# A change to a kernel

A Trainium2 kernel in Tile for eight cores. Each change is traced through the code before it is run; then its result is given, and at the end why.

## The inputs

From the reference program:

~~~python
kernel_name = 'mk_metaformer_d1_conv_nhwc512_r4_fe1062'
_drawn_inputs = setup_float32
def setup_float32(seed: int=0):
    np.random.seed(seed)
    _w = jnp.asarray
    def _rec_inputs():
        import jax
        import jax.numpy as jnp
        _gk = jax.random.key(0)
        x = -0.000125 + 0.9999 * jax.random.normal(jax.random.fold_in(_gk, 1), (16, 16, 16, 128), jnp.float32)
        return x
    x = _rec_inputs()
    def _L0_conv_setup():
        import jax, jax.numpy as jnp
        import numpy as np
        B, H, W, C = (16, 16, 16, 128)
        DIM, VDIM = (64, 64)
        key = jax.random.key(0)
        ks = jax.random.split(key, 5)
        s = 0.02
        return {'x': jax.random.normal(ks[0], (B, H, W, C), jnp.float32), 'Wq': jax.random.normal(ks[1], (C, DIM), jnp.float32) * s, 'bq': jnp.zeros((DIM,), jnp.float32), 'Wk': jax.random.normal(ks[2], (C, VDIM), jnp.float32) * s, 'bk': jnp.zeros((VDIM,), jnp.float32), 'Wv': jax.random.normal(ks[3], (C, VDIM), jnp.float32) * s, 'bv': jnp.zeros((VDIM,), jnp.float32), 'Wr': jax.random.normal(ks[4], (DIM, C), jnp.float32) * s, 'br': jnp.zeros((C,), jnp.float32)}
    _L0_conv_all = _L0_conv_setup()
    _L0_conv_in = {k: v for k, v in _L0_conv_all.items() if k in ('Wq', 'bq', 'Wk', 'bk', 'Wv', 'bv', 'Wr', 'br')}
    del _L0_conv_all
    def _L0_ffn_setup():
        import jax, jax.numpy as jnp
        import numpy as np
        NUM_EXPERTS = 8
        TOP_K = 2
        key = jax.random.key(0)
        ks = jax.random.split(key, 6)
        B, S, D, F, E = (2, 512, 128, 384, NUM_EXPERTS)
        scale = 0.02
        return {'x': jax.random.normal(ks[0], (B, S, D), dtype=jnp.float32), 'Wg': jax.random.normal(ks[1], (D, E), dtype=jnp.float32) * scale, 'W1': jax.random.normal(ks[2], (E, D, F), dtype=jnp.float32) * scale, 'W2': jax.random.normal(ks[3], (E, F, D), dtype=jnp.float32) * scale, 'W3': jax.random.normal(ks[4], (E, D, F), dtype=jnp.float32) * scale, 'b3': jax.random.normal(ks[5], (E, F), dtype=jnp.float32) * scale}
    _L0_ffn_all = _L0_ffn_setup()
    _L0_ffn_in = {k: v for k, v in _L0_ffn_all.items() if k in ('Wg', 'W1', 'W2', 'W3', 'b3')}
    del _L0_ffn_all
    return {'x': x, 'L0_conv_Wq': _L0_conv_in['Wq'], 'L0_conv_bq': _L0_conv_in['bq'], 'L0_conv_Wk': _L0_conv_in['Wk'], 'L0_conv_bk': _L0_conv_in['bk'], 'L0_conv_Wv': _L0_conv_in['Wv'], 'L0_conv_bv': _L0_conv_in['bv'], 'L0_conv_Wr': _L0_conv_in['Wr'], 'L0_conv_br': _L0_conv_in['br'], 'L0_ffn_Wg': _L0_ffn_in['Wg'], 'L0_ffn_W1': _L0_ffn_in['W1'], 'L0_ffn_W2': _L0_ffn_in['W2'], 'L0_ffn_W3': _L0_ffn_in['W3'], 'L0_ffn_b3': _L0_ffn_in['b3']}
def setup_float32(seed=0):
    import zlib
    import numpy as np
    out = dict(_drawn_inputs(seed))
    spreads = {'L0_conv_bq': (0.0, 0.8),
     'L0_conv_bk': (0.0, 0.8),
     'L0_conv_bv': (0.0, 0.8),
     'L0_conv_br': (0.0, 0.1)}
    factors = {'L0_conv_Wq': 8.0,
     'L0_conv_Wk': 8.0,
     'L0_conv_Wv': 8.0,
     'L0_conv_Wr': 8.0,
     'L0_ffn_Wg': 8.0,
     'L0_ffn_W1': 7.884,
     'L0_ffn_W2': 7.832,
     'L0_ffn_W3': 7.863,
     'L0_ffn_b3': 8.0}
    for name, (base, spread) in spreads.items():
        noise = np.random.default_rng([zlib.crc32(name.encode()), seed]).standard_normal(out[name].shape)
        drawn = base * np.exp(spread * noise) if base else spread * noise
        out[name] = jnp.asarray(drawn.astype(out[name].dtype))
    for name, factor in factors.items():
        out[name] = (out[name] * factor).astype(out[name].dtype)
    return out
def setup_inputs():
    return {k: jnp.asarray(v).astype(jnp.bfloat16) for k, v in setup_float32(0).items()}
~~~

## The kernel

This version passes the check below.

~~~python
import concourse.bass as bass
import concourse.tile as tile
from concourse import mybir
from concourse.masks import make_identity
BF = mybir.dt.bfloat16
F32 = mybir.dt.float32
ALU = mybir.AluOpType
ACTF = mybir.ActivationFunctionType
AX = mybir.AxisListType
NB = 2
TOK = 256
C = 128
DIM = 64
E = 8
F = 384
NF = 3
GC = 144
SENTINEL = 3.0e38
def input_shard_spec():
    return {"x": (("core_a", "core_b", "hbm"), None, None, None)}
def kernel(tc, ins, outs):
    nc = tc.nc
    out = outs[0]
    with (
        tc.sbuf_pool(name="const", bufs=1) as cp,
        tc.sbuf_pool(name="work", bufs=2) as wp,
        tc.sbuf_pool(name="moe", bufs=8) as mp,
        tc.psum_pool(name="acc", bufs=1) as accp,
        tc.psum_pool(name="hg", bufs=2) as hgp,
        tc.psum_pool(name="scr", bufs=1) as scp,
    ):
        x_sb = [cp.tile([128, 2, C], BF, name=f"x{b}") for b in range(NB)]
        wvk = cp.tile([128, 128], BF, name="wvk")
        wq = cp.tile([128, DIM], BF, name="wq")
        rw = cp.tile([DIM, GC], BF, name="rw")
        wg = cp.tile([128, E], BF, name="wg")
        bq = cp.tile([DIM, 1], BF, name="bq")
        br = cp.tile([128, 1], BF, name="br")
        w1 = cp.tile([128, E, F], BF, name="w1")
        w3n = cp.tile([E, F], BF, name="w3n")
        w3p = cp.tile([128, E, F], BF, name="w3p")
        w2 = cp.tile([128, E, NF, C], BF, name="w2")
        def load_x(b):
            nc.sync.dma_start(
                out=x_sb[b][:],
                in_=ins["x"][b].rearrange("h w c -> (h w) c").rearrange("(p j) c -> p j c" if b == 0 else "(j p) c -> p j c", j=2),
            )
        def load_w(dst, src, e0):
            nc.sync.dma_start(out=dst[:, e0:e0 + 4], in_=src[e0:e0 + 4].rearrange("e d f -> d e f"))
        def load_w2(e0):
            nc.sync.dma_start(out=w2[:, e0:e0 + 4, :, :],
                              in_=ins["L0_ffn_W2"][e0:e0 + 4].rearrange("e (p j) d -> p e j d", j=NF))
        load_x(0)
        nc.sync.dma_start(out=wq[:], in_=ins["L0_conv_Wq"][:, :])
        load_x(1)
        nc.sync.dma_start(out=rw[:, 0:128], in_=ins["L0_conv_Wr"][:, :])
        nc.sync.dma_start(out=wg[:], in_=ins["L0_ffn_Wg"][:, :])
        nc.sync.dma_start(out=wvk[:, 0:64], in_=ins["L0_conv_Wk"][:, :])
        nc.sync.dma_start(out=wvk[:, 64:128], in_=ins["L0_conv_Wv"][:, :])
        load_w(w3p, ins["L0_ffn_W3"], 0)
        def load_rest():
            load_w(w1, ins["L0_ffn_W1"], 4)
            load_w2(0)
            load_w2(4)
        def pair(shape, dt, name):
            return [cp.tile(shape, dt, name=f"{name}_{b}") for b in range(NB)]
        warm = cp.tile([1, 8], F32, name="warm")
        ident = cp.tile([128, 128], BF, name="ident")
        zero = cp.tile([128, 256], BF, name="zero")
        nhalf = cp.tile([128, 2], F32, name="nhalf")
        iw = cp.tile([128, 136], BF, name="iw")
        cent = cp.tile([128, 128], BF, name="cent")
        idh = cp.tile([128, 128], BF, name="idh")
        b127 = cp.tile([128, 1], F32, name="b127")
        s127 = cp.tile([128, 1], F32, name="s127")
        top = cp.tile([128, NB, 2, 8], F32, name="top")
        wglo = cp.tile([128, E], BF, name="wglo")
        wrT = cp.tile([128, DIM], BF, name="wrT")
        wqT = cp.tile([DIM, 128], BF, name="wqT")
        wqr = cp.tile([128, GC], BF, name="wqr")
        acc = [accp.tile([128, 2, 136], F32, name=f"acc{b}") for b in range(NB)]
        st = pair([128, 2, 9], F32, "st")
        mv = pair([128, 2, 2], F32, "mv")
        rs = pair([128, 2], F32, "rs")
        xn = pair([128, 2, C], BF, "xn")
        xnT = pair([128, TOK], BF, "xnT")
        xT = pair([128, TOK], BF, "xT")
        nm = pair([128, 1], F32, "nm")
        ex = pair([128, TOK], BF, "ex")
        sm = pair([128, 1], F32, "sm")
        rv = pair([128, 1], F32, "rv")
        kx = pair([128, 2, 64], BF, "kx")
        xq = pair([128, 2, GC], BF, "xq")
        vm = pair([64, TOK], BF, "vm")
        m_sb = pair([64, GC], BF, "m_sb")
        st2 = pair([128, 2, 9], F32, "st2")
        mv2 = pair([128, 2, 2], F32, "mv2")
        rs2 = pair([128, 2], F32, "rs2")
        xt = pair([128, 2, C], BF, "xt")
        xtT = pair([128, 2, 128], BF, "xtT")
        xt1 = pair([128, 2, 128], BF, "xt1")
        lg = pair([128, 2, 8], F32, "lg")
        m8 = pair([128, 2, 8], F32, "m8")
        half = pair([128, 2], F32, "half")
        rep = pair([128, 2, 8], F32, "rep")
        nb = pair([128, 2], F32, "nb")
        nmr = pair([128, 2], F32, "nmr")
        th = pair([128, 2, 8], F32, "th")
        mask = pair([128, 2, 8], F32, "mask")
        cw = pair([128, 2, 8], BF, "cw")
        cT = pair([8, 2, 128], BF, "cT")
        cb = pair([128, E, 2, 128], BF, "cb")
        xC = pair([128, E, 2, 128], BF, "xC")
        P = {}
        small = [nc.vector, nc.gpsimd]
        def scr(b, shape, dt, name):
            return scp.tile(shape, dt, name=name, tag=f"scr{b}")
        def rstd(r, var):
            nc.gpsimd.tensor_tensor(r, var, nhalf[:], op=ALU.pow)
        def set_eps(s, eps):
            nc.vector.memset(s[:, :, 6:8], 0.0)
            nc.vector.memset(s[:, :, 8:9], 128.0 * eps)
        def stats(b):
            for j in range(2):
                nc.vector.bn_stats(out=st[b][:, j, 0:6], in_=x_sb[b][:, j, :])
            for j in range(2):
                nc.vector.bn_aggr(out=mv[b][:, j, :], in_=st[b][:, j, :])
        def x_norm(b, j):
            nc.vector.tensor_scalar(xn[b][:, j, :], x_sb[b][:, j, :], mv[b][:, j, 0:1], rs[b][:, j:j + 1],
                                    op0=ALU.subtract, op1=ALU.mult)
        def x_transpose(b):
            pt = hgp.tile([128, 2, 128], BF, name="pt2", tag="ph")
            for j in range(2):
                nc.tensor.transpose(pt[:, j, :], x_sb[b][:, j, :], ident[:])
            nc.scalar.copy(xT[b][:], pt[:].rearrange("p j t -> p (j t)"))
        def xn_transpose(b):
            pt = P["pt", b] = scr(b, [128, 2, 128], BF, "pt")
            for j in range(2):
                nc.tensor.transpose(pt[:, j, :], xn[b][:, j, :], ident[:])
        def xnT_copy(b):
            nc.vector.tensor_copy(xnT[b][:], P["pt", b][:].rearrange("p j t -> p (j t)"))
        def kv(b):
            pk = P["pk", b] = scr(b, [128, 512], F32, "pk")
            nc.tensor.matmul(pk[:, 0:TOK], lhsT=wvk[:], rhs=xnT[b][:], start=True, stop=True)
        def kv_max(b):
            nc.vector.tensor_reduce(nm[b][:], P["pk", b][:, 0:TOK], axis=AX.X, op=ALU.max, negate=True)
        def kv_exp(b):
            nc.scalar.activation(out=ex[b][:], in_=P["pk", b][:, 0:TOK], func=ACTF.Exp, bias=nm[b][:], scale=1.0, accum_out=sm[b][:])
        def k_transpose(b):
            pt = P["pt3", b] = scr(b, [128, 2, 64], BF, "pt3")
            for j in range(2):
                nc.tensor.transpose(pt[:, j, :], ex[b][0:64, j * 128:(j + 1) * 128], ident[0:64, 0:64])
        def kx_copy(b):
            nc.vector.tensor_copy(kx[b][:], P["pt3", b][:])
        def kv_recip(b):
            nc.vector.reciprocal(rv[b][:], sm[b][:])
        def v_norm(b):
            small[b].tensor_scalar(vm[b][:], ex[b][64:128, :], rv[b][64:128, :], None, op0=ALU.mult)
        def q_mm(b):
            pq = P["pq", b]
            for j in range(2):
                nc.tensor.matmul(pq[:, j, :], lhsT=xnT[b][:, j * 128:(j + 1) * 128], rhs=wqr[:], start=False, stop=True, skip_group_check=True)
        def q_bias(b):
            pq = P["pq", b] = hgp.tile([128, 2, GC], F32, name="pq", tag="ph")
            nc.tensor.matmul(pq[:], lhsT=bq[:].to_broadcast([64, 128]), rhs=rw[:].unsqueeze(1).to_broadcast([64, 2, GC]),
                             start=True, stop=False, skip_group_check=True)
        def m_mm(b):
            pm = P["pm", b] = scr(b, [128, 512], F32, "pm")
            for j in range(2):
                nc.tensor.matmul(pm[0:64, 0:GC], lhsT=kx[b][:, j, :], rhs=xq[b][:, j, :], start=(j == 0), stop=(j == 1))
        def m_scale(b):
            if b == 0:
                nc.vector.tensor_scalar_mul(m_sb[b][:], P["pm", b][0:64, 0:GC], rv[b][0:64, :])
            else:
                nc.scalar.mul(m_sb[b][:], P["pm", b][0:64, 0:GC], rv[b][0:64, :])
        def acc_base(b):
            brb = br[:].to_broadcast([128, 128])
            kw = dict(stop=False, skip_group_check=True)
            nc.tensor.matmul(acc[b][:], lhsT=brb, rhs=iw[:].unsqueeze(1).to_broadcast([128, 2, 136]), start=True, **kw)
            nc.tensor.matmul(acc[b][:, :, 128:136], lhsT=brb, rhs=wglo[:].unsqueeze(1).to_broadcast([128, 2, 8]), start=False, **kw)
            for j in range(2):
                xTj = xT[b][:, j * 128:(j + 1) * 128]
                nc.tensor.matmul(acc[b][:, j, :], lhsT=xTj, rhs=iw[:], start=False, **kw)
                nc.tensor.matmul(acc[b][:, j, 128:136], lhsT=xTj, rhs=wglo[:], start=False, **kw)
        def acc_attn(b):
            for j in range(2):
                vj = vm[b][:, j * 128:(j + 1) * 128]
                nc.tensor.matmul(acc[b][:, j, :], lhsT=vj, rhs=m_sb[b][:, 0:136], start=False, stop=False, skip_group_check=True)
                nc.tensor.matmul(acc[b][:, j, 128:136], lhsT=vj, rhs=m_sb[b][:, 136:144], start=False, stop=True, skip_group_check=True)
        def prep_wg():
            ps = P["g0"] = hgp.tile([128, 512], F32, name="g0", tag="pg")
            nc.tensor.matmul(ps[:, 0:8], lhsT=cent[:], rhs=wg[:], start=True, stop=True)
        def prep_wg_copy():
            nc.vector.tensor_copy(iw[:, 128:136], P["g0"][:, 0:8])
            nc.vector.tensor_sub(wglo[:], P["g0"][:, 0:8], iw[:, 128:136])
        def prep_t():
            ps = hgp.tile([128, 512], BF, name="g2", tag="ph")
            nc.tensor.transpose(ps[0:64, 0:128], wq[:], ident[:])
            nc.scalar.copy(wqT[:], ps[0:64, 0:128])
        def prep_rt():
            ps = hgp.tile([128, 512], BF, name="g1", tag="ph")
            nc.tensor.transpose(ps[:, 0:64], rw[:, 0:128], ident[0:64, 0:64])
            nc.scalar.copy(wrT[:], ps[:, 0:64])
        def prep_rg():
            ps = hgp.tile([128, 512], F32, name="g3", tag="pg")
            nc.tensor.matmul(ps[0:64, 0:8], lhsT=wrT[:], rhs=iw[:, 128:136], start=True, stop=False)
            nc.tensor.matmul(ps[0:64, 0:8], lhsT=wrT[:], rhs=wglo[:], start=False, stop=True)
            P["rg"] = ps
        def prep_rg_copy():
            ps = P["rg"]
            nc.vector.tensor_copy(rw[:, 128:136], ps[0:64, 0:8])
            nc.vector.tensor_sub(rw[:, 136:144], ps[0:64, 0:8], rw[:, 128:136])
        def prep_qr():
            ps = P["qr"] = hgp.tile([128, 512], F32, name="g4", tag="ph")
            nc.tensor.matmul(ps[:, 0:GC], lhsT=wqT[:], rhs=rw[:], start=True, stop=True)
        def prep_qr_copy():
            nc.scalar.copy(wqr[:], P["qr"][:, 0:GC])
        w3neg = tc.dram_tile([E * F], BF, name="w3neg")
        def w3_neg():
            nc.scalar.mul(w3n[:], w3n[:], -1.0)
            nc.sync.dma_start(out=w3neg[:].rearrange("(p f) -> p f", p=E), in_=w3n[:])
            load_w(w3p, ins["L0_ffn_W3"], 4)
            load_w(w1, ins["L0_ffn_W1"], 0)
        def w3_fold(e0):
            n = 4 * F
            nc.gpsimd.dma_start(out=w3p[0:127, e0:e0 + 4, :].rearrange("p e f -> p (e f)"),
                                in_=w3neg[e0 * F:e0 * F + n].rearrange("(o f) -> o f", o=1).to_broadcast([127, n]),
                                accum_op=ALU.add)
        def w3_bias():
            nc.sync.dma_start(out=w3p[127:128, :, :], in_=ins["L0_ffn_b3"].rearrange("e f -> (e f)").rearrange("(o e f) -> o e f", o=1, e=E))
        def pe_keep_busy(n, w=256):
            for _ in range(n):
                nc.tensor.matmul(acc[1][:].rearrange("p j c -> p (j c)")[:, 0:w], lhsT=zero[:, 0:128], rhs=zero[:, 0:w], start=True, stop=True)
        def ln_stats(b):
            for j in range(2):
                nc.vector.bn_stats(out=st2[b][:, j, 0:6], in_=acc[b][:, j, 0:128])
            for j in range(2):
                nc.vector.bn_aggr(out=mv2[b][:, j, :], in_=st2[b][:, j, :])
            rstd(rs2[b][:], mv2[b][:, :, 1])
        def gate_lg(b):
            (nc.vector.tensor_copy if b == 0 else nc.scalar.copy)(lg[b][:], acc[b][:, :, 128:136])
        def gate_top(b):
            for j in range(2):
                nc.vector.max(out=m8[b][:, j, :], in_=lg[b][:, j, :])
            nc.vector.tensor_copy(top[:, b, :, 0:2], m8[b][:, :, 0:2])
            nc.vector.tensor_add(half[b][:], m8[b][:, :, 0], m8[b][:, :, 1])
            for j in range(2):
                nc.vector.match_replace(out=rep[b][:, j, :], in_to_replace=top[:, b, j, :], in_values=lg[b][:, j, :],
                                        imm_value=-SENTINEL)
        def gate_mask(b):
            nc.vector.tensor_tensor(mask[b][:], rep[b][:], lg[b][:], op=ALU.not_equal)
        def gate_bias(b):
            nc.vector.scalar_tensor_tensor(nb[b][:], in0=half[b][:], scalar=-0.5, in1=rs2[b][:], op0=ALU.mult, op1=ALU.mult)
        def ln_apply(b, j):
            nc.vector.tensor_scalar(xt[b][:, j, :], acc[b][:, j, 0:128], mv2[b][:, j, 0:1], rs2[b][:, j:j + 1],
                                    op0=ALU.subtract, op1=ALU.mult)
        def ln_bias(b):
            nc.vector.scalar_tensor_tensor(nmr[b][:], in0=mv2[b][:, :, 0], scalar=-1.0, in1=rs2[b][:], op0=ALU.mult, op1=ALU.mult)
        def ln_apply_act(b, j):
            nc.scalar.activation(out=xt[b][:, j, :], in_=acc[b][:, j, 0:128], func=ACTF.Identity,
                                 scale=rs2[b][:, j:j + 1], bias=nmr[b][:, j:j + 1])
        def xt_transpose_act(b):
            pt = scr(b, [128, 2, 128], BF, "pt4")
            for j in range(2):
                nc.tensor.transpose(pt[:, j, :], xt[b][:, j, :], ident[:])
            nc.scalar.copy(xtT[b][:], pt[:])
            nc.gpsimd.tensor_scalar(xt1[b][:], xtT[b][:], s127[:], b127[:], op0=ALU.mult, op1=ALU.add)
        def gate_tanh(b, js=(0, 1)):
            for j in js:
                nc.scalar.activation(out=th[b][:, j, :], in_=lg[b][:, j, :], func=ACTF.Tanh,
                                     scale=rs2[b][:, j:j + 1], bias=nb[b][:, j:j + 1])
        def xt_transpose(b, j):
            pt = P["pt4", b, j] = hgp.tile([128, 128], BF, name="pt4", tag="pg")
            nc.tensor.transpose(pt[:], xt[b][:, j, :], ident[:])
        def xtT_copy(b, j):
            nc.vector.tensor_copy(xtT[b][:, j, :], P["pt4", b, j][:])
        def xt1_copy(b, j):
            if j == 0:
                nc.scalar.activation(out=xt1[b][:, j, :], in_=P["pt4", b, j][:], func=ACTF.Identity, scale=s127[:], bias=b127[:])
            else:
                nc.gpsimd.tensor_scalar(xt1[b][:, j, :], xtT[b][:, j, :], s127[:], b127[:], op0=ALU.mult, op1=ALU.add)
        def gate_cw(b, j=slice(0, 2)):
            nc.vector.scalar_tensor_tensor(cw[b][:, j, :], in0=th[b][:, j, :], scalar=1.0, in1=mask[b][:, j, :], op0=ALU.add, op1=ALU.mult)
        def gate_cwT(b, js=(0, 1)):
            pt = P["pt5", b] = hgp.tile([128, 2, 128], BF, name="pt5", tag="pg") if b == 0 else scr(1, [128, 2, 128], BF, "pt5")
            for j in js:
                nc.tensor.transpose(pt[0:8, j, :], cw[b][:, j, :], ident[:])
        def gate_cT(b, j):
            if b == 0:
                nc.vector.tensor_scalar_mul(cT[b][:, j, :], P["pt5", b][0:8, j, :], 0.5)
            else:
                nc.scalar.mul(cT[b][:, j, :], P["pt5", b][0:8, j, :], 0.5)
        def bcast_pe(b, j, e0, n, t):
            pb = P["pb", b, j, e0] = scr(t, [128, n, 128], F32, "pb")
            for i in range(n):
                nc.tensor.matmul(pb[:, i, :], lhsT=cw[b][:, j, e0 + i:e0 + i + 1].to_broadcast([128, 128]), rhs=idh[:], start=True, stop=True)
        def xc_dve(b, j, e0, i0, n):
            nc.vector.tensor_mul(xC[b][:, e0 + i0:e0 + i0 + n, j, :], P["pb", b, j, e0][:, i0:i0 + n, :],
                                 xt1[b][:, j:j + 1, :].to_broadcast([128, n, 128]))
        def cb_act(b, j, e0, n):
            nc.scalar.copy(cb[b][:, e0:e0 + n, j, :], P["pb", b, j, e0][:])
        def xc_pool_j(b, j, e0, n):
            for e in range(e0, e0 + n):
                nc.gpsimd.tensor_mul(xC[b][:, e, j, :], xt1[b][:, j, :], cb[b][:, e, j, :])
        def bcast_dma(b, j0, e0):
            for e in range(e0, E):
                nc.sync.dma_start(out=cb[b][:, e, j0:, :], in_=cT[b][e:e + 1, j0:, :].unsqueeze(1).to_broadcast([1, 128, 2 - j0, 128]))
        def xc_pool(b, j0, e0):
            for e in range(e0, E):
                nc.gpsimd.tensor_mul(xC[b][:, e, j0:, :], xt1[b][:, j0:, :], cb[b][:, e, j0:, :])
        NU = E * NF // 4
        NT = 4 * NU
        acts = {}
        def unit(k):
            t, u = divmod(k, NU)
            return t // 2, t % 2, [divmod(4 * u + i, NF) for i in range(4)], u == NU - 1
        def moe_h(k, act=True):
            if k >= NT:
                return
            b, j, ef, _ = unit(k)
            ph = P["h", k] = hgp.tile([128, 4, 128], F32, name="ph", tag="ph")
            for i, (e, f) in enumerate(ef):
                nc.tensor.matmul(ph[:, i, :], lhsT=w1[:, e, f::NF], rhs=xtT[b][:, j, :], start=True, stop=True)
            if act:
                moe_s(k)
        def moe_s(k):
            s = P["s", k] = mp.tile([128, 4, 128], BF, name="s")
            nc.scalar.activation(out=s[:], in_=P["h", k][:], func=ACTF.Silu)
        def moe_g(k, act=True):
            if k >= NT:
                return
            b, j, ef, _ = unit(k)
            P["g", k] = []
            for i0, n, tag in ((0, 4, "pg"),) if k < NT - 1 else ((0, 2, "pg"), (2, 2, "ph")):
                pg = hgp.tile([128, 4, 128], F32, name="pg", tag=tag)
                for i in range(i0, i0 + n):
                    e, f = ef[i]
                    nc.tensor.matmul(pg[:, i, :], lhsT=w3p[:, e, f::NF], rhs=xC[b][:, e, j, :], start=True, stop=True)
                P["g", k].append((i0, n, pg))
            if act:
                moe_act(k)
        def moe_act(k):
            act = P["act", k] = mp.tile([128, 4, 128], BF, name="act")
            for i0, n, pg in P["g", k]:
                nc.vector.tensor_mul(act[:, i0:i0 + n, :], pg[:, i0:i0 + n, :], P["s", k][:, i0:i0 + n, :])
        def moe_o(k):
            if k < 0:
                return
            b, j, ef, last = unit(k)
            act = P["act", k]
            for i, (e, f) in enumerate(ef):
                nc.tensor.matmul(acc[b][:, j, 0:128], lhsT=act[:, i, :], rhs=w2[:, e, f, :],
                                 start=False, stop=(last and i == 3), skip_group_check=True)
        ET = mybir.EngineType
        with tc.manual_schedule(engines={ET.PE, ET.Activation, ET.DVE, ET.Pool, ET.SP}):
            nc.vector.memset(warm[:], 0.0)
            nc.scalar.activation(out=warm[:], in_=warm[:], func=ACTF.Exp)
            nc.vector.memset(zero[:], 0.0)
            nc.vector.memset(nhalf[:], -0.5)
            for b in range(NB):
                set_eps(st[b], 1e-6)
                set_eps(st2[b], 1e-5)
            nc.vector.memset(top[:], SENTINEL)
            make_identity(nc, ident[:])
            nc.gpsimd.dma_start(out=w3n[:], in_=ins["L0_ffn_W3"][:, 127, :])
            nc.gpsimd.dma_start(out=bq[:], in_=ins["L0_conv_bq"][:].rearrange("(p o) -> p o", o=1))
            pe_keep_busy(8)
            stats(0)
            rstd(rs[0][:], mv[0][:, :, 1])
            nc.gpsimd.dma_start(out=br[:], in_=ins["L0_conv_br"][:].rearrange("(p o) -> p o", o=1))
            x_transpose(0)
            nc.vector.tensor_copy(iw[:, 0:128], ident[:])
            nc.vector.tensor_scalar_mul(idh[:], ident[:], 0.5)
            nc.vector.tensor_scalar_add(cent[:], ident[:], -1.0 / 128.0)
            nc.vector.tensor_copy(b127[:], ident[:, 127:128])
            nc.vector.tensor_scalar(s127[:], ident[:, 127:128], -1.0, 1.0, op0=ALU.mult, op1=ALU.add)
            prep_t()
            pe_keep_busy(3)
            stats(1)
            w3_neg()
            x_transpose(1)
            prep_rt()
            prep_wg()
            pe_keep_busy(2)
            pe_keep_busy(1, 128)
            x_norm(0, 0)
            x_norm(0, 1)
            rstd(rs[1][:], mv[1][:, :, 1])
            w3_fold(0)
            w3_fold(4)
            w3_bias()
            load_rest()
            prep_wg_copy()
            xn_transpose(0)
            xnT_copy(0)
            prep_rg()
            prep_rg_copy()
            kv(0)
            pe_keep_busy(1, 128)
            prep_qr()
            pe_keep_busy(2)
            prep_qr_copy()
            q_bias(0)
            kv_max(0)
            kv_exp(0)
            x_norm(1, 0)
            q_mm(0)
            nc.scalar.copy(xq[0][:], P["pq", 0][:])
            k_transpose(0)
            acc_base(0)
            x_norm(1, 1)
            xn_transpose(1)
            nc.scalar.copy(xnT[1][:], P["pt", 1][:].rearrange("p j t -> p (j t)"))
            kx_copy(0)
            kv_recip(0)
            m_mm(0)
            q_bias(1)
            kv(1)
            q_mm(1)
            nc.scalar.copy(xq[1][:], P["pq", 1][:])
            v_norm(0)
            m_scale(0)
            kv_max(1)
            kv_exp(1)
            acc_attn(0)
            pe_keep_busy(4)
            k_transpose(1)
            nc.scalar.activation(out=warm[:], in_=ex[1][0:1, 0:8], func=ACTF.Silu)
            ln_stats(0)
            pe_keep_busy(6)
            acc_base(1)
            gate_lg(0)
            gate_top(0)
            gate_bias(0)
            gate_tanh(0)
            nc.scalar.copy(kx[1][:], P["pt3", 1][:])
            ln_apply(0, 0)
            ln_apply(0, 1)
            gate_mask(0)
            gate_cw(0, slice(0, 1))
            xt_transpose(0, 0)
            xtT_copy(0, 0)
            xt1_copy(0, 0)
            xt_transpose(0, 1)
            bcast_pe(0, 0, 0, 4, 0)
            gate_cw(0, slice(1, 2))
            xtT_copy(0, 1)
            kv_recip(1)
            v_norm(1)
            xt1_copy(0, 1)
            moe_h(0)
            xc_dve(0, 0, 0, 0, 2)
            moe_h(1, act=False)
            m_mm(1)
            m_scale(1)
            moe_s(1)
            xc_dve(0, 0, 0, 2, 2)
            moe_g(0, act=False)
            gate_cwT(0, (1,))
            gate_cT(0, 1)
            bcast_dma(0, 1, 0)
            moe_act(0)
            moe_h(2)
            bcast_pe(0, 0, 4, 4, 1)
            cb_act(0, 0, 4, 4)
            xc_pool_j(0, 0, 4, 2)
            acc_attn(1)
            ln_stats(1)
            gate_lg(1)
            xc_pool_j(0, 0, 6, 2)
            moe_g(1)
            gate_top(1)
            moe_h(3)
        tok = out.rearrange("b h w c -> (b h w) c").rearrange("(r t) c -> t r c", r=8)
        LO = [0, TOK, TOK + 128, TOK + 192]
        HI = LO[1:] + [2 * TOK]
        dests = [tok[0:TOK].rearrange("(p j) r c -> p r j c", j=2)]
        dests += [tok[LO[i]:HI[i]].rearrange("(q t) r c -> q r t c", t=2) for i in range(1, 4)]
        every = [cp.tile([(HI[i] - LO[i]) // 2, 8, 2, C], BF, name=f"every{i}") for i in range(4)]
        ys = [cp.tile([128, w], BF, name=f"y{i}") for i, w in enumerate((2 * C, C, C))]
        srcs = [ys[0][:], ys[1][:], ys[2][0:64, :], ys[2][64:128, :]]
        with tc.collective(replica_groups=[list(range(8))], shared_outs=[t[:] for t in every], sems=4) as cc:
            def send(i):
                cc.remote_dma_broadcast_einops(every[i][:], srcs[i], remote_sem=cc.sems[i],
                                                repeat="R p (j c) -> S p R j c" if i == 0 else "R (q t) c -> S q R t c",
                                                sizes={"j": 2} if i == 0 else {"t": 2})
            def store(i):
                cc.wait_inc(cc.sems[i], 16, acquire=[every[i][:]])
                (nc.scalar if i == 3 else nc.sync).dma_start(out=dests[i], in_=every[i][:])
            with tc.manual_schedule(engines={ET.PE, ET.Activation, ET.DVE, ET.Pool}):
                for k in range(NT):
                    if k != NT - 4:
                        moe_g(k + 2)
                    moe_h(k + 4)
                    if k == NT - 5:
                        moe_g(k + 3)
                    moe_o(k)
                    if k == 0:
                        xc_pool(0, 1, 0)
                        gate_bias(1)
                        gate_mask(1)
                        ln_bias(1)
                        gate_tanh(1, (0,))
                    elif k == 1:
                        gate_tanh(1, (1,))
                    elif k == 2:
                        gate_cw(1)
                    elif k == 3:
                        gate_cwT(1)
                        gate_cT(1, slice(0, 2))
                        bcast_dma(1, 0, 0)
                    elif k == 4:
                        ln_apply_act(1, 0)
                    elif k == 5:
                        ln_apply_act(1, 1)
                    elif k == 6:
                        xt_transpose_act(1)
                        xc_pool(1, 0, 0)
                    if k == 2 * NU - 1:
                        nc.scalar.copy(ys[0][:].rearrange("p (j c) -> p j c", j=2), acc[0][:, :, 0:128])
                        send(0)
                    elif k == 3 * NU - 1:
                        nc.scalar.copy(ys[1][:], acc[1][:, 0, 0:128])
                        send(1)
                    elif k == NT - 1:
                        nc.vector.tensor_copy(ys[2][:], acc[1][:, 1, 0:128])
                        send(2)
                        send(3)
            for i in range(4):
                store(i)
~~~

## The check

Each version is built for the chip and then run in the instruction-level simulator with its race detector on. The run must end, and the outputs must be finite and agree with the reference within bounds. A version can fail by a data race, a semaphore race, a deadlock, NaN or inf, wrong values, a read of memory that it has not written, or a refusal by the build. The simulator fills memory that was never written with NaN and refuses most reads of bytes that still belong to an earlier tile. Tile gives a tile its slot at its first write; tiles of one tag take their slots in the order in which the code first writes them, while other ready work may be reordered; a deadlock over slots is found when the kernel is built.

## Change 1, to the kernel above

~~~diff
--- before.py
+++ after.py
@@ -285,11 +285,8 @@
             pt = P["pt5", b] = hgp.tile([128, 2, 128], BF, name="pt5", tag="pg") if b == 0 else scr(1, [128, 2, 128], BF, "pt5")
             for j in js:
                 nc.tensor.transpose(pt[0:8, j, :], cw[b][:, j, :], ident[:])
-        def gate_cT(b, j):
-            if b == 0:
-                nc.vector.tensor_scalar_mul(cT[b][:, j, :], P["pt5", b][0:8, j, :], 0.5)
-            else:
-                nc.scalar.mul(cT[b][:, j, :], P["pt5", b][0:8, j, :], 0.5)
+        def gate_cT(b, j=slice(0, 2)):
+            nc.scalar.mul(cT[b][:, j, :], P["pt5", b][0:8, j, :], 0.5)
         def bcast_pe(b, j, e0, n, t):
             pb = P["pb", b, j, e0] = scr(t, [128, n, 128], F32, "pb")
             for i in range(n):
@@ -491,10 +488,13 @@
                 for k in range(NT):
                     if k != NT - 4:
                         moe_g(k + 2)
-                    moe_h(k + 4)
+                    for i in {1: [5, 6], 2: [7, 8], 3: [9], 4: [10], 5: [11], 6: [], 7: []}.get(k, [k + 4])[:1]:
+                        moe_h(i)
                     if k == NT - 5:
                         moe_g(k + 3)
                     moe_o(k)
+                    if k in (1, 2):
+                        moe_h(4 + 2 * k)
                     if k == 0:
                         xc_pool(0, 1, 0)
                         gate_bias(1)
@@ -507,7 +507,7 @@
                         gate_cw(1)
                     elif k == 3:
                         gate_cwT(1)
-                        gate_cT(1, slice(0, 2))
+                        gate_cT(1)
                         bcast_dma(1, 0, 0)
                     elif k == 4:
                         ln_apply_act(1, 0)
~~~

### Trace

1. The diff, hunk by hunk.
 - Hunk 1: `gate_cT` loses its branch on `b`. Both halves now use `nc.scalar.mul(cT[b][:, j, :], P["pt5", b][0:8, j, :], 0.5)`, and `j` gains the default `slice(0, 2)`. It touches `cT`, the PSUM tile `pt5` (tag `pg` for b=0, `scr1` for b=1) and the ScalarE queue.
 - Hunk 2: in the main loop `moe_h(k + 4)` becomes a table lookup with `[:1]`, and an extra `moe_h(4 + 2 * k)` follows `moe_o(k)` at k = 1 and 2. It touches tag `ph` (2 bufs), `s` (8 bufs), PE order and ACT order.
 - Hunk 3: `gate_cT(1, slice(0, 2))` becomes `gate_cT(1)`, which is the same index.

2. Hunk 1, operands. For b=0 the call is `gate_cT(0, 1)`: `cT[0][:, 1, :]` is [8,128] BF in SBUF and `pt5[0:8, 1, :]` is [8,128] BF in PSUM. The Trainium skill's PSUM page lets ScalarE read PSUM at any dtype on an element-aligned address; the offset is 128*2 = 256 bytes. Only half 1 was transposed, by `gate_cwT(0, (1,))`, and only half 1 is read. The write goes to SBUF. The operand is legal.

3. Hunk 1, order on ACT within the first manual schedule. ACT now has: `moe_s(0)`, `m_scale(1)`, `moe_s(1)`, `gate_cT(0,1)`, `moe_s(2)`, `cb_act`. Does `gate_cT` wait on something behind it? It needs the transpose of `cw[0][:,1,:]`, which PE issues after `moe_g(0, act=False)`. `moe_g(0)` needs `xC[0]` entries from `xc_dve` for e=0,1 (unit 0 has ef (0,0),(0,1),(0,2),(1,0)), and the `pg` slot.

 Tag `pg` order near here is pt4(0,0), pt4(0,1), g(0), pt5(0), g(1). `pt5` takes the slot of pt4(0,1), whose readers are `xtT_copy(0,1)` on DVE; `xt1_copy(0,1)` reads `xtT`, not PSUM. Both come earlier. g(1) takes g(0)'s slot after `moe_act(0)` on DVE. `moe_act(0)` needs `s0` from ACT, before `gate_cT`. Previously DVE did `gate_cT` before `moe_act(0)`; now DVE does not block there. g(2) later takes pt5's slot after ACT's `gate_cT`, which is ahead. No cycle.

4. `bcast_dma(0, 1, 0)` on SP reads `cT[0][e:e+1, 1:, :]`; Tile generates the wait on the ACT write instead of DVE. `cT` half 0 of b=0 is never written, but the slice `j0:` = 1: excludes it.

5. Hunk 2, the table. NU = 8*3//4 = 6, NT = 24. First block traced h(0..3) and g(0), g(1).
 - k=0: default [4], h(4).
 - k=1: [5,6][:1] gives h(5), then after `moe_o(1)`, h(4+2)=h(6).
 - k=2: h(7), then after `moe_o(2)`, h(8).
 - k=3: h(9). k=4: h(10). k=5: h(11). k=6, 7: empty list, no h.
 - k=8: default h(12). k=9: h(13). Last: k=19 h(23), k=20.. returns on k >= NT.

 Each of 4..23 appears once: 4,5,6,7,8,9,10,11,12,...,23. No unit is dropped or doubled.

6. Is `s(k)` written before `moe_g(k)` reads `P["s", k]`? g(k+2) at iteration k needs h(k+2): the h units lead by at least that everywhere. At k=8, g(10), h(10) done at k=4; at k=9 g(11), done at k=5; at k=10 g(12), done at k=8. The lead returns to four. Closed in Python order, no missing key.

7. Slots of `s`, 8 bufs under tag `s`. s(n) takes the slot of s(n-8), released by `moe_act(n-8)`. h(8) at the end of k=2 needs s(0), read by `moe_act(0)` in the first block. h(9) at k=3 needs act(1), first block. h(10) at k=4 needs act(2), issued at k=0; h(11) at k=5 needs act(3), at k=1. At most h(11) with act(7) issued: four outstanding. The depth of 8 is enough.

8. Tag `ph`, 2 bufs. h(n) needs Silu of h(n-2). At k=1: h(5) takes the slot of h(3), whose Silu is early on ACT; h(6) takes h(4)'s, whose Silu is issued at k=0. h(8) takes h(6)'s slot, Silu at k=1. What sits ahead of these Silus on ACT? At k=0: s(4), `gate_tanh(1,(0,))`. k=1: s(5), s(6), then `gate_tanh(1,(1,))`. k=2: s(7), s(8). k=3: s(9), `gate_cT(1)`. `gate_tanh` needs `lg`, `rs2`, `nb`: `gate_bias(1)` on DVE after act(2) in k=0.

 Is there a ring through act(2)? It needs g(2) on PE, needing `xC` e=2,3 of j=0 (units 8..11: e=2 f=2, e=3 f 0..2), written by `xc_dve(…,2,2)`. Nothing depends on the later Silu.

9. New early h units: which `xtT` do they read? h(6..11) have t=1: b=0, j=1, `xtT[0][:, 1, :]`, written by `xtT_copy(0, 1)` in the first block. h(12) has b=1, j=0 and reads `xtT[1]`, written by `xt_transpose_act(1)` at k=6. Original h(12) sat at k=8, and it still does. Does an h(12) get advanced past k=6? The table stops at 11, so no.

10. `xC` reads: g(6) at k=4 reads `xC[0][:, e, 1, :]`, written by `xc_pool(0,1,0)` issued at k=0. g(12) at k=10 reads `xC[1]`, from `xc_pool(1,0,0)` at k=6. These lines are unchanged.

11. `gate_cT(1)` at k=3 on ACT: `pt5` under `scr1` is transposed by `gate_cwT(1)` at k=3, after `gate_cw(1)` on DVE at k=2. PE has h(9) ahead, needing h(7)'s Silu, issued at k=2 on ACT, ahead. At k=6 `pt4` takes `scr1` after that ACT read. ACT at k=4: s(10), `ln_apply_act(1,0)`; k=5: s(11), `ln_apply_act(1,1)`; k=6: copy after the PE transposes. PE at k=6: g(8), o(6), transposes. g(8) needs the `pg` slot of g(6), hence act(6), needing s(6), done. No loop.

12. Acts have 8 bufs and o(k) timing is unchanged: act(k+2) is issued at k, and o(k) follows. Tail: k=19 issues g(21), h(23), g(22), o(19); k=20 skips g(22); k=21 g(23) with a second half in `ph`, taking h(22)'s slot, whose Silu is done. Unchanged.

13. `acc[1]` is read by `ln_apply_act` before `moe_o(12)` at k=12. Values: each scaling by 0.5 is exact in BF apart from underflow, so ACT and DVE agree.

14. Forecast: the riskiest new access is h(8) at k=2, with `s` slot 0 and the `ph` slot of h(6); it is closed by `moe_act(0)` in the first block and by the Silu of 6 ahead on ACT. No fault was met; a pass is expected.

Verdict before the run: it passes the check (chance of passing: 95 in 100).

### Result

The version passed the check.

## Why change 1 passed

A near version read memory that it had not written, or went out of bounds:

~~~text
concourse.bass_interp.WorkerFailure: Worker process crashed during simulation: 1 (exit code 1), 2 (exit code 1), 3 (exit code 1), 4 (exit code 1), 5 (exit code 1), 6 (exit code 1), 7 (exit code 1), 8 (exit code 1)
Worker 1 raised RuntimeError: Attempt to read data for sbuf tensor xtT_1_185 (id: 69) accessed memory that's uninitialized
(The other workers' errors are in this exception's `raised`, and on stderr.)
~~~

From that version to this one:

~~~diff
--- before.py
+++ after.py
@@ -489,10 +489,11 @@
                     if k != NT - 4:
                         moe_g(k + 2)
-                    moe_h(k + (4 if k < 2 else 5 if k < 3 else 6))
+                    for i in {1: [5, 6], 2: [7, 8], 3: [9], 4: [10], 5: [11], 6: [], 7: []}.get(k, [k + 4])[:1]:
+                        moe_h(i)
                     if k == NT - 5:
                         moe_g(k + 3)
                     moe_o(k)
                     if k in (1, 2):
-                        moe_h(k + 5 + (k == 2))
+                        moe_h(4 + 2 * k)
                     if k == 0:
                         xc_pool(0, 1, 0)
~~~

The place that could break is the pull-forward of the `moe_h` units. Units 6 to 11 have t=1, so they read `xtT[0][:, 1, :]`, which `xtT_copy(0, 1)` writes in the first block. Unit 12 has t=2, so it reads `xtT[1]`, whose only writer is `xt_transpose_act(1)` at k=6, issued after that trip's `moe_h` line.

In this version the table ends at 11: `5: [11], 6: [], 7: []`. Unit 12 therefore falls to the default `k + 4` at k=8, two trips after the write.

The near version used `k + (4 if k < 2 else 5 if k < 3 else 6)`. Its late trips issue 9, 10 and 11 at k=3, 4 and 5, then 12 at k=6 and 13 at k=7. Unit 12 thus stood ahead of `xt_transpose_act(1)`, which matches the message's uninitialized `xtT_1_185`. The message names the tensor but not the reader; in the code `moe_h(12)` at k=6 is the only read of `xtT[1]` that stands ahead of its write.

The deciding rule comes from the code and the message: a tile's writer must precede its reader in code order. The slots hold too. s(8) reuses the buffer of s(0), read by `moe_act(0)` in the first block, and h(8) reuses the `ph` slot of h(6), whose Silu is issued at k=1.

On a chip. No chip run of this version is shown, and a pass in the simulator leaves that open.

The trace in hindsight. The forecast was right. Step 9 decided it: it asked whether h(12) is advanced past the write of `xtT[1]` at k=6 and closed that by the table stopping at 11. The near version's run shows this was the live risk, although step 14 named h(8) as the riskiest access. The result settles the doubts about a slot cycle in `ph`, `s` and `pg`, and about moving `gate_cT(0, 1)` to ScalarE, as far as the simulator's checks go. No step rested on left-out lines.

To carry over. When a software-pipelined loop issues units earlier, find the first unit whose index crosses to another tile and check that it is still issued after that tile's writer, counting the order of the lines within the trip.
